# A change to a kernel

A Trainium2 kernel in raw Bass. Each change is traced through the code before it is run; then its result is given, and at the end why.

## The inputs

From the reference program:

~~~python
kernel_name = 'mk_xattn_ffn_d1_seqx_r4_da0f9e'
~~~

The reference program's inputs, by name, type and shape:

~~~text
x: float32 [2, 1024, 256]
ctx_1024: float32 [2, 77, 256]
mask_BxSxS2_ik0: int32 [2, 1024, 77]
L0_xattn_Wq: float32 [256, 256]
L0_xattn_bq: float32 [256]
L0_xattn_Wk: float32 [256, 256]
L0_xattn_bk: float32 [256]
L0_xattn_Wv: float32 [256, 256]
L0_xattn_bv: float32 [256]
L0_xattn_Wo: float32 [256, 256]
L0_xattn_bo: float32 [256]
L0_ffn_ln1_g: float32 [256]
L0_ffn_ln1_b: float32 [256]
L0_ffn_attn_w: float32 [256, 256]
L0_ffn_ln2_g: float32 [256]
L0_ffn_ln2_b: float32 [256]
L0_ffn_gate_w: float32 [8, 256]
L0_ffn_gate_proj: float32 [8, 1024, 256]
L0_ffn_up_proj: float32 [8, 1024, 256]
L0_ffn_down_proj: float32 [8, 256, 1024]
~~~

## The kernel

This version passes the check below. Parts that the changes do not touch are left out, as marked.

~~~python
from contextlib import ExitStack
import concourse.bass as bass
from concourse import mybir
F32 = mybir.dt.float32
F32R = mybir.dt.float32r
BF16 = mybir.dt.bfloat16
I32 = mybir.dt.int32
U32 = mybir.dt.uint32
ALU = mybir.AluOpType
ACT = mybir.ActivationFunctionType
AX_X = mybir.AxisListType.X
P = 128
BATCH, SEQ, D, KEYS = 2, 1024, 256, 77
HEADS, HD = 16, 16
KD = D // P
# ... lines 16 to 29 stand in the diff
BLOCKS = FULL_BLOCKS + EXPERTS - 1
USUAL_BLOCKS = FULL_BLOCKS + EXPERTS // 2
SPARE = EXPERTS - 1
# ... lines 33 to 41 left out
EPS = 1e-5
NEG = -1e9
SCALE = 1.0 / HD ** 0.5
def chunk_heads(c):
# ... lines 46 to 51 stand in the diff
    first = np.array([chunk_heads(c)[0] for c in range(CHUNKS)])
    return (head[:, :, None] == first[None, :, None] + np.arange(CHUNK_SLOTS)).astype(np.float32)
PT_ROUNDS = -(-CHUNKS // 4)
SMALL, CONSTS = 4, 8
CHUNK_SLOTS = max(chunk_heads(c)[1] for c in range(CHUNKS))
# ... lines 57 to 67 left out
def number(step):
    return step.unroll * step[0] + step[1]
LN1, XT, QK, PV, PROJ, LN2, MIX, LIST, SCATTER = range(9)
def within(tile, count):
    t = number(tile)
    return not isinstance(t, int) or 0 <= t < count
def wait_count(eng, sem, count):
    if not isinstance(count, int) or count > 0:
        eng.wait_ge(sem, count)
def wait_apart(eng, sem, count, met):
    eng.wait_ge(sem, count)
    eng.sem_inc(met, 1)
def pipeline(eng, body, count, lag, first, unroll=2, begin=0):
# ... lines 81 to 88 left out
def xattn_moe(nc, x, ctx, mask, wqT, wkT, wvT, woT, awT, gwT, columns, bv, bo, slot_rows, experts, out):
    with ExitStack() as stack:
        def sb(name, shape, dt=F32):
            return stack.enter_context(nc.sbuf_tensor(name, shape, dt))
        def sem(name):
            return stack.enter_context(nc.semaphore(name))
        z2_rows = nc.dram_tensor("z2_rows", (TOKENS + P, D), F32).ap()
        acc_rows = nc.dram_tensor("acc_rows", (TOKENS + P, D), F32).ap()
        v_rows = nc.dram_tensor("v_rows", (SCORES, BATCH * VW), F32).ap()
# ... lines 98 to 110 stand in the diff
        bv_sb = sb("bv", [P, D])
        bo_sb = sb("bo", [P, D])
        stats = sb("stats", [P, 2, 6])
        mv = [sb(f"mv{i}", [P, 2, 2]) for i in range(4)]
        var_eps = [sb(f"var_eps{i}", [P, 2]) for i in range(4)]
        rstd = [sb(f"rstd{i}", [P, 2]) for i in range(4)]
        shift = [sb(f"shift{i}", [P, 2]) for i in range(4)]
        rows = sb("rows", [P, GATHERS, D])
        xn = rows[:, 0:2, :]
        xnT = sb("xnT", [P, 2, KD, P])
        s_max = sb("s_max", [P, 2, HEADS])
        o_rec = sb("o_rec", [P, 2, HEADS])
        o_sb = sb("o_sb", [P, 2, D])
        z2 = rows[:, 2:4, :]
        tT = sb("tT", [P, 2, KD, P])
        expert_f = sb("expert_f", [P, EXPERTS])
        list_base = sb("list_base", [P, EXPERTS])
        top = sb("top", [P, 2, 8])
        top_i = sb("top_i", [P, 2, 8], U32)
        top_f = sb("top_f", [P, 2, TOPK])
        hot = sb("hot", [P, 2, TOPK, EXPERTS])
        chosen = sb("chosen", [P, 2, EXPERTS], BF16)
        before = sb("before", [P, 2, EXPERTS], BF16)
        place = sb("place", [P, 2, EXPERTS])
# ... lines 135 to 138 left out
        gap = sb("gap", [P, 2, 1])
        e2 = sb("e2", [P, 2, 1])
# ... lines 141 to 144 left out
        J = BLOCKS + 1
# ... lines 146 to 158 left out
        first = sb("first", [1, J])
# ... lines 160 to 177 left out
        y = o_sb
        tiles_only = ExitStack()
        def tile_sb(name, shape):
# ... lines 181 to 187 stand in the diff
        p_sb = tile_sb("p_sb", [P, 2, SCORES])
        pT = tile_sb("pT", [P, 2, CHUNKS, P])
        v_heads = tile_sb("v_heads", [P, HEADS, BATCH, VW])
        v_flat = tile_sb("v_flat", [P, CHUNKS, BATCH, VW])
        slots = tile_sb("slots", [P, CHUNKS, CHUNK_SLOTS])
# ... lines 193 to 195 left out
        wq_sb, wk_sb, wv_sb, wo_sb, aw_sb = (tile_sb(n, [P, KD, D]) for n in ("wq", "wk", "wv", "wo", "aw"))
        xf, z, h = (tile_sb(n, [P, 2, D]) for n in ("xf", "z", "h"))
        qT, oT, uT = (tile_sb(n, [P, 2, KD, P]) for n in ("qT", "oT", "uT"))
# ... lines 199 to 211 left out
        consts = sem("consts")
        sel_step, head_step = sem("sel_step"), sem("head_step")
        ctxT_ps, ctxT_done, k_ps, v_ps, k_done, v_done, v_out, v_in, v_split = (
            sem(n) for n in ("ctxT_ps", "ctxT_done", "k_ps", "v_ps", "k_done", "v_done", "v_out", "v_in", "v_split"))
        ceil_step, ceil_done, xb_done = sem("ceil_step"), sem("ceil_done"), sem("xb_done")
        st = [sem(f"st{i}") for i in range(4)]
        var = [sem(f"var{i}") for i in range(4)]
        eps = [sem(f"eps{i}") for i in range(4)]
        rs = [sem(f"rs{i}") for i in range(4)]
        sh = [sem(f"sh{i}") for i in range(4)]
        xn_done, xnT_ps, xnT_done, q_ps, q_done = (
            sem(n) for n in ("xn_done", "xnT_ps", "xnT_done", "q_ps", "q_done"))
        s_ps, s_done, max_done, sub_done, p_done, pT_ps, pT_done = (
            sem(n) for n in ("s_ps", "s_done", "max_done", "sub_done", "p_done", "pT_ps", "pT_done"))
        o_ps, orec_done, o_done, oT_ps, oT_done, wo_ps, x1_done = (
            sem(n) for n in ("o_ps", "orec_done", "o_done", "oT_ps", "oT_done", "wo_ps", "x1_done"))
        xf_done, z_done, uT_ps, uT_done, aw_ps, h_done, z2_done, tT_ps, tT_done, lg_ps = (
            sem(n) for n in ("xf_done", "z_done", "uT_ps", "uT_done", "aw_ps", "h_done", "z2_done",
                             "tT_ps", "tT_done", "lg_ps"))
        acc_done, acc_out = sem("acc_done"), sem("acc_out")
        z2_out = [sem(f"z2_out{i}") for i in range(2)]
        pad_out, fill_done, fill_out = sem("pad_out"), sem("fill_done"), sem("fill_out")
        top_done, topi_done, topf_done, hot_done, chosen_done, before_done, gap_done, e2_done, rank_ps = (
            sem(n) for n in ("top_done", "topi_done", "topf_done", "hot_done", "chosen_done",
                             "before_done", "gap_done", "e2_done", "rank_ps"))
        place_done, picked_done, esum_done, w1_done, pair_done = (
            sem(n) for n in ("place_done", "picked_done", "esum_done", "w1_done", "pair_done"))
# ... lines 239 to 247 left out
        dve_met, pool_met = sem("dve_met"), sem("pool_met")
# ... lines 249 to 255 left out
        def of(tensor, tile):
            return tensor[:, number(tile)]
# ... lines 258 to 331 left out
        def _(pool):
# ... lines 333 to 335 left out
            nc.gpsimd.memset(ones[:, :], 1.0).then_inc(consts, 1)
            nc.gpsimd.memset(half_neg[:, :], -0.5).then_inc(consts, 1)
            nc.gpsimd.memset(v_heads[:, :, :, HD:VW], 1.0).then_inc(consts, 1)
            nc.gpsimd.memset(before[:, 0, :], 0.0).then_inc(consts, 1)
            pool.wait_ge(sel_step, 3)
            nc.gpsimd.affine_select(out=ident[:, :], in_=ident[:, :], compare_op=ALU.not_equal, fill=1.0,
                                    base=0, pattern=[[-1, P]], channel_multiplier=1).then_inc(consts, 1)
            nc.gpsimd.affine_select(out=below[:, :], in_=below[:, :], compare_op=ALU.is_ge, fill=1.0,
# ... lines 344 to 350 stand in the diff
            nc.gpsimd.iota(tokens[:, :, :], pattern=[[P, TILES], [0, TOPK]], base=0, channel_multiplier=1).then_inc(iota_done, 1)
            nc.gpsimd.memset(fill[:, :, 1], 0).then_inc(iota_done, 1)
            nc.gpsimd.memset(zeros[:, :], 0.0).then_inc(iota_done, 1)
            def add_bias(i):
                pool.wait_ge(x_in[i], 32)
# ... lines 356 to 383 stand in the diff
                    for k in range(TOPK):
# ... lines 385 to 397 stand in the diff
                                                ALU.subtract).then_inc(sub_done, 1)
            pipeline(pool, tiles, TILES, SCATTER, SCATTER)
            def split(slot, expert):
# ... lines 401 to 403 left out
            for par in range(2):
                pool.wait_ge(listed[par], 16 * TOPK * TILES // 2)
                pool.wait_ge(z2_out[par], 16 * TILES // 2)
# ... lines 407 to 447 left out
        def _(act_e):
# ... lines 449 to 451 left out
            act_e.dma_start(slots[:, :, :], slot_rows).then_inc(small_in, 16)
# ... lines 453 to 455 left out
            act_e.wait_ge(small_in, 16 * SMALL)
            def tiles(it):
                t0, t1, t2, t3, t4, t5, t6, t7 = (back(it, lag) for lag in (LN1, XT, QK, PV, PROJ, LN2, MIX, LIST))
                def weights_out(r):
# ... lines 460 to 505 stand in the diff
            def split(slot, expert):
                for k in range(KD):
                    at, cols = k * 2 * INTER, 2 * INTER
                    nc.scalar.activation(weights(split_w, slot, SPLIT, at, cols),
                                         weights(w_raw, slot, WCOLS, at, cols), ACT.Copy).then_inc(gu_hi[k], 1)
            act_e.wait_ge(acc_out, 16 * TILES)
            act_e.wait_ge(raw_ready, 1)
# ... lines 513 to 515 left out
            def experts_(it, only=None):
# ... lines 517 to 533 left out
                if has(a):
                    act_e.wait_ge(tb_ps, number(a) + 1)
                    wait_count(act_e, tbl_done, number(a) - 1)
                    for k in range(KD):
                        nc.scalar.activation(tbT[:, a.par, k, :], bank[6][:, k * P:(k + 1) * P], ACT.Identity,
                                             bias=vecs[:, b2_c, k:k + 1], scale=vecs[:, g2_c, k:k + 1]).then_inc(tb_done, 1)
# ... lines 540 to 542 left out
        def _(dve):
            dve.wait_ge(iota_done, 6)
            nc.vector.tensor_scalar(fill[:, :, 0], fill[:, :, 0], P - 1, TOKENS, ALU.bitwise_and, ALU.bitwise_or).then_inc(fill_done, 1)
            dve.wait_ge(ctxT_ps, 1)
            nc.vector.tensor_copy(ctxT[:, :, :, :], bank[0][:, 0:KD * BATCH * KEYS]).then_inc(ctxT_done, 1)
            def norm_stats(norm, src, t):
                nc.vector.bn_stats(stats[:, t[1], :], src).then_inc(st[norm], 1)
            def norm_moments(norm, t):
                wait_apart(dve, st[norm], number(t) + 1, dve_met)
                nc.vector.bn_aggr(mv[norm][:, t[1], :], stats[:, t[1], :]).then_inc(var[norm], 1)
            def norm_shift(norm, t):
                par = t[1]
                dve.wait_ge(rs[norm], number(t) + 1)
                nc.vector.tensor_scalar(shift[norm][:, par:par + 1], mv[norm][:, par, 0:1], rstd[norm][:, par:par + 1], -1.0,
                                        ALU.mult, ALU.mult).then_inc(sh[norm], 1)
            def norm_apply(norm, dst, src, t, done):
                dve.wait_ge(rs[norm], number(t) + 1)
                nc.vector.tensor_scalar(dst, src, mv[norm][:, t[1], 0:1], rstd[norm][:, t[1]:t[1] + 1],
# ... lines 561 to 566 stand in the diff
                        if number(t0) == SCATTER:
# ... lines 568 to 621 stand in the diff
                    nc.vector.tensor_tensor(hot[:, par, :, :], expert_f[:, :].unsqueeze(1).to_broadcast([P, TOPK, EXPERTS]),
# ... lines 623 to 670 stand in the diff
                    wait_count(dve, listed[par], 16 * TOPK * t7[0])
                    weight = pair[:, par, :, :].bitcast(F32)
                    dve.wait_ge(esum_done, n)
                    nc.vector.reciprocal(weight[:, 0, 1:2], e_sum[:, par, :]).then_inc(w1_done, 1)
                    dve.wait_ge(picked_done, n)
                    with nc.allow_low_precision(reason="one of eight is not 0: a whole number under 2^24"):
                        nc.vector.tensor_reduce(pos[:, par, :], picked[:, par, :, :], AX_X, ALU.add)
# ... lines 678 to 683 stand in the diff
            dve.wait_ge(consts, CONSTS)
            dve.wait_ge(v_ps, 1)
            for b in range(BATCH):
# ... lines 687 to 703 stand in the diff
            nc.vector.tensor_scalar(ceil_f[:, :, :], mask_i, 0.0, 3e38, ALU.not_equal, ALU.mult).then_inc(ceil_step, 1)
            dve.wait_ge(ceil_step, 1)
            nc.vector.tensor_scalar(ceil_f[:, :, :], ceil_f[:, :, :], NEG / SCALE, None, ALU.add).then_inc(ceil_step, 1)
            dve.wait_ge(ceil_step, 2)
# ... lines 708 to 710 left out
            nc.vector.tensor_scalar(over[0:1, 0, :], steps[0:1, 0:TILES], float(P), None, ALU.mult).then_inc(router_const, 1)
# ... lines 712 to 807 left out
        def _(pe):
# ... lines 809 to 828 left out
            def tiles(it):
                t1, t2, t3, t4, t5, t6, t7 = (back(it, lag) for lag in (XT, QK, PV, PROJ, LN2, MIX, LIST))
                def transposed(dst, src):
                    for k in range(KD):
                        done = nc.tensor.transpose(dst[:, k * P:(k + 1) * P], src[:, k * P:(k + 1) * P], ident[:, :])
                    return done
                def row_product(dst, rows_T, w):
                    for k in range(KD):
                        done = nc.tensor.matmul(dst, rows_T[:, k, :], w[:, k, :], start=k == 0, stop=k == KD - 1)
                    return done
# ... lines 839 to 936 stand in the diff
            nc.tensor.matmul(bank[0][:, 0:EXPERTS], ones[:, :], before[:, 0, :], start=True, stop=True).then_inc(cnt_ps, 1)
            pe.wait_ge(place_done, TILES)
            pe.wait_ge(tab_done, 1)
            def three_products(dst, hi, lo, parity, at, cols, first, last):
# ... lines 941 to 953 left out
            def experts_(it, only=None):
# ... lines 955 to 980 left out
                if has(c):
# ... lines 982 to 988 left out
                    last.then_inc(y_ps, 1)
            pipeline(pe, experts_, USUAL_BLOCKS, 2, 4, GATHERS)
            blocks_behind(pe, experts_, 2)
_INS = ["x", "ctx", "mask", "wqT", "wkT", "wvT", "woT", "awT", "gwT", "columns", "bv", "bo", "slot_rows", "experts"]
def kernel(**inputs):
    import numpy as np
    import concourse.bacc as bacc
# ... lines 996 to 1010 stand in the diff
    arrays, args = {}, []
    for name in _INS:
        v = np.ascontiguousarray(laid[name])
# ... lines 1014 to 1019 left out
~~~

## The check

Each version is built for the chip and then run in the instruction-level simulator with its race detector on. The run must end, and the outputs must be finite and agree with the reference within bounds. A version can fail by a data race, a semaphore race, a deadlock, NaN or inf, wrong values, a read of memory that it has not written, or a refusal by the build. The simulator fills memory that was never written with NaN and refuses most reads of bytes that still belong to an earlier tile. The race detector takes semaphore waits and drains, with what follows from them, as order. Queue order serves between TensorE's matmuls and transposes, except in the row-tile case below; on another engine it does not order a compute instruction's write after an earlier compute instruction's read, whatever the distance. It also counts as data races, when nothing orders them, two engines on one PSUM bank and 32-partition quadrant, reads included; two matmuls from different row tiles of one tiling mode into one bank and quadrant; and two Pool instructions in which different Q7 cores both read or both write the same 16 partitions, the cores being counted from each operand's start partition. A wait on an engine's compute instruction covers its earlier compute instructions. Most reads of SBUF or PSUM bytes last written under another tensor's name are refused, padding included.

## Change 1, to the kernel above

~~~diff
--- before.py
+++ after.py
@@ -16,14 +16,16 @@
 TOKENS = BATCH * SEQ
 TILES = TOKENS // P
 HALF_HEADS = HEADS // KD
-BANK_HEADS = 512 // KEYS
+ROW_GROUPS, PAIR = 4, 2
+STRIP = P // ROW_GROUPS
+BANK_HEADS = KD * PAIR
 SCORES = HEADS * KEYS
-FULL_BANKS = HEADS // BANK_HEADS
-FULL_HEADS = FULL_BANKS * BANK_HEADS
-RANKS_AT = (HEADS - FULL_HEADS) * KEYS
+BANK_SCORES = BANK_HEADS * KEYS
+PART_BANKS = ROW_GROUPS // 2
+PART_HEADS = PART_BANKS * BANK_HEADS
 CHUNKS = -(-SCORES // P)
-LOGITS_AT = HEADS * (HD + 1)
 VW = HD + 1
+LOGITS_AT = HEADS * VW
 EXPERTS, INTER, TOPK = 8, 1024, 2
 IC = INTER // P
 FULL_BLOCKS = TOKENS * TOPK // P
@@ -46,6 +48,11 @@
     width = min(P, SCORES - c * P)
     first = c * P // KEYS
     return first, (c * P + width - 1) // KEYS - first + 1
+def head_columns():
+    import numpy as np
+    r, m, q = np.meshgrid(np.arange(ROW_GROUPS), np.arange(KD), np.arange(PAIR), indexing="ij")
+    head = (m * HALF_HEADS + r * PAIR + q).reshape(-1)
+    return (head[:, None] * HD + np.arange(HD)[None, :]).reshape(-1)
 def slot_rows():
     import numpy as np
     head = (np.arange(CHUNKS)[None, :] * P + np.arange(P)[:, None]) // KEYS
@@ -98,13 +105,14 @@
         lists = nc.dram_tensor("lists", (LIST_ROWS, 2), I32).ap()
         psum = stack.enter_context(nc.psum_tensor("psum", [P, 8, 512], F32))
         bank = [psum[:, i, :] for i in range(8)]
+        o_bank, h_bank, qx_bank, proj_bank = bank[4], bank[5][:, 0:D], bank[6], bank[7][:, 0:D]
+        ranks_ps = bank[ROW_GROUPS - 1][:, BANK_SCORES:BANK_SCORES + EXPERTS]
         ident = sb("ident", [P, P])
         below = sb("below", [P, P], BF16)
         ones = sb("ones", [P, P], BF16)
         half_neg = sb("half_neg", [P, 1])
-        head_of = sb("head_of", [P, HALF_HEADS])
-        row_i = sb("row_i", [P, HALF_HEADS], I32)
-        row_f = sb("row_f", [P, HALF_HEADS])
+        head_of = sb("head_of", [P, PAIR])
+        row_i = sb("row_i", [P, PAIR], I32)
         gw_sb = sb("gw", [P, KD, EXPERTS])
         vecs = sb("vecs", [P, 6, KD])
         bq_c, bk_c, g1_c, b1_c, g2_c, b2_c = range(6)
@@ -181,7 +189,7 @@
             return tiles_only.enter_context(nc.sbuf_tensor(name, shape, F32))
         x1_sb = tile_sb("x1_sb", [P, TILES, D])
         x_sb = tile_sb("x_sb", [P, TILES, D])
-        k_diag = tile_sb("k_diag", [P, BATCH, KD, HALF_HEADS, KEYS])
+        k_pair = tile_sb("k_pair", [P, BATCH, KD, PAIR, KEYS])
         ceil_f = tile_sb("ceil_f", [P, TILES, KEYS])
         mask_i = ceil_f[:, :, :].bitcast(I32)
         s_sb = tile_sb("s_sb", [P, 2, SCORES])
@@ -344,7 +352,7 @@
                                     base=0, pattern=[[-1, P]], channel_multiplier=1).then_inc(consts, 1)
             nc.gpsimd.affine_select(out=upto[:, :, :], in_=upto[:, :, :], compare_op=ALU.is_ge, fill=0.0,
                                     base=0, pattern=[[1, EXPERTS], [-1, EXPERTS]], channel_multiplier=0).then_inc(consts, 1)
-            nc.gpsimd.iota(row_i[:, :], pattern=[[-HD, HALF_HEADS]], base=0, channel_multiplier=1).then_inc(consts, 1)
+            nc.gpsimd.iota(row_i[:, :], pattern=[[-HD, PAIR]], base=HD, channel_multiplier=1).then_inc(consts, 1)
             nc.gpsimd.iota(expert_i[:, :], pattern=[[1, EXPERTS]], base=0, channel_multiplier=0).then_inc(iota_done, 1)
             nc.gpsimd.iota(steps_i[:, :], pattern=[[1, J]], base=0, channel_multiplier=0).then_inc(iota_done, 1)
             nc.gpsimd.iota(fill[:, :, 0], pattern=[[1, LIST_COLS]], base=0, channel_multiplier=LIST_COLS).then_inc(iota_done, 1)
@@ -356,28 +364,37 @@
                 nc.gpsimd.tensor_tensor(x1_sb[:, 4 * i:4 * i + 4, :], x_sb[:, 4 * i:4 * i + 4, :],
                                         bo_sb[:, :].unsqueeze(1).to_broadcast([P, 4, D]), ALU.add).then_inc(xb_done, 1)
             pool.wait_ge(small_in, 16 * SMALL)
-            def inverse_root(norm, t, used=None):
+            def root_ready(norm, t):
+                par = t[1]
+                wait_apart(pool, var[norm], number(t) + 1, pool_met)
+                nc.gpsimd.tensor_scalar(var_eps[norm][:, par:par + 1], mv[norm][:, par, 1:2], EPS, None, ALU.add).then_inc(eps[norm], 1)
+            def root(norm, t, used=None):
                 par = t[1]
                 if used is not None:
                     wait_count(pool, used, number(t) - 1)
-                wait_apart(pool, var[norm], number(t) + 1, pool_met)
-                nc.gpsimd.tensor_scalar(var_eps[norm][:, par:par + 1], mv[norm][:, par, 1:2], EPS, None, ALU.add).then_inc(eps[norm], 1)
                 pool.wait_ge(eps[norm], number(t) + 1)
                 nc.gpsimd.tensor_tensor(rstd[norm][:, par:par + 1], var_eps[norm][:, par:par + 1], half_neg[:, :], ALU.pow).then_inc(rs[norm], 1)
             def tiles(it):
                 t0, t2, t5, t6, t8 = (back(it, lag) for lag in (LN1, QK, LN2, MIX, SCATTER))
+                if within(t5, TILES):
+                    root_ready(1, t5)
+                    root(1, t5)
+                if within(t6, TILES):
+                    pool.wait_ge(h_done, number(t6) + 1)
+                    nc.gpsimd.tensor_tensor(of(x_sb, t6), of(x1_sb, t6), h[:, t6[1], :], ALU.add).then_inc(acc_done, 1)
+                    root_ready(3, t6)
+                    root(3, t6)
                 if within(t0, TILES):
-                    inverse_root(0, t0, xn_done)
+                    root_ready(0, t0)
+                if within(t5, TILES):
+                    root_ready(2, t5)
+                    root(2, t5, z_done)
+                if within(t0, TILES):
+                    root(0, t0, xn_done)
                     if isinstance(number(t0), int) and number(t0) < 4:
                         add_bias(number(t0))
                     if isinstance(number(t0), int) and number(t0) == SCATTER - 1:
                         pool.wait_ge(fill_out, 16)
-                if within(t5, TILES):
-                    inverse_root(1, t5)
-                if within(t6, TILES):
-                    inverse_root(3, t6)
-                if within(t5, TILES):
-                    inverse_root(2, t5, z_done)
                 if within(t8, TILES):
                     par = t8[1]
                     wait_apart(pool, pair_done, number(t8) + 1, pool_met)
@@ -385,13 +402,10 @@
                         nc.gpsimd.indirect_dma_start(
                             lists, bass.IndirectOffsetOnAxis(ap=pos[:, par, k:k + 1], axis=0),
                             pair[:, par, k, :], None, bounds_check=LIST_ROWS - 1).then_inc(listed[par], 16)
-                if within(t6, TILES):
-                    pool.wait_ge(h_done, number(t6) + 1)
-                    nc.gpsimd.tensor_tensor(of(x_sb, t6), of(x1_sb, t6), h[:, t6[1], :], ALU.add).then_inc(acc_done, 1)
                 if within(t2, TILES):
                     par = t2[1]
                     s3 = s_sb[:, par, :].rearrange("p (h k) -> p h k", h=HEADS)
-                    for part, (h0, h1) in enumerate(((0, FULL_HEADS), (FULL_HEADS, HEADS))):
+                    for part, (h0, h1) in enumerate(((0, PART_HEADS), (PART_HEADS, HEADS))):
                         pool.wait_ge(max_done, 2 * number(t2) + part + 1)
                         nc.gpsimd.tensor_tensor(s3[:, h0:h1, :], s3[:, h0:h1, :],
                                                 s_max[:, par, h0:h1].unsqueeze(2).to_broadcast([P, h1 - h0, KEYS]),
@@ -460,46 +474,44 @@
                     c0 = 4 * r
                     n = min(4, CHUNKS - c0)
                     act_e.wait_ge(pT_ps, PT_ROUNDS * number(t3) + r + 1)
-                    nc.scalar.activation(pT[:, t3[1], c0:c0 + n, :], bank[4 + r % 2][:, 0:n * P], ACT.Copy).then_inc(pT_done, 1)
+                    nc.scalar.activation(pT[:, t3[1], c0:c0 + n, :], bank[r][:, 0:n * P], ACT.Copy).then_inc(pT_done, 1)
                 def norm_apply(norm, dst, src, t, done):
                     act_e.wait_ge(sh[norm], number(t) + 1)
                     nc.scalar.activation(dst, src, ACT.Identity, bias=shift[norm][:, t[1]:t[1] + 1],
                                          scale=rstd[norm][:, t[1]:t[1] + 1]).then_inc(done, 1)
-                if within(t2, TILES):
-                    act_e.wait_ge(q_ps, number(t2) + 1)
-                    for m in range(KD):
-                        nc.scalar.activation(qT[:, t2[1], m, :], bank[6][:, m * P:(m + 1) * P], ACT.Identity,
-                                             bias=vecs[:, bq_c, m:m + 1]).then_inc(q_done, 1)
-                if within(t3, TILES):
-                    weights_out(0)
-                    weights_out(1)
                 if within(t7, TILES):
                     act_e.wait_ge(gap_done, number(t7) + 1)
                     nc.scalar.activation(e2[:, t7[1], :], gap[:, t7[1], :], ACT.Exp).then_inc(e2_done, 1)
-                if within(t5, TILES):
-                    norm_apply(2, z[:, t5[1], :], xf[:, t5[1], :], t5, z_done)
+                if within(t1, TILES):
+                    act_e.wait_ge(xnT_ps, number(t1) + 1)
+                    nc.scalar.activation(xnT[:, t1[1], :, :], qx_bank[:, 0:D], ACT.Copy).then_inc(xnT_done, 1)
                 if within(t4, TILES):
                     act_e.wait_ge(oT_ps, number(t4) + 1)
-                    nc.scalar.activation(oT[:, t4[1], :, :], bank[7][:, 0:D], ACT.Copy).then_inc(oT_done, 1)
-                if within(t1, TILES):
-                    act_e.wait_ge(xnT_ps, number(t1) + 1)
-                    nc.scalar.activation(xnT[:, t1[1], :, :], bank[6][:, 0:D], ACT.Copy).then_inc(xnT_done, 1)
-                if within(t3, TILES):
-                    weights_out(2)
+                    nc.scalar.activation(oT[:, t4[1], :, :], proj_bank, ACT.Copy).then_inc(oT_done, 1)
+                if within(t5, TILES):
+                    norm_apply(2, z[:, t5[1], :], xf[:, t5[1], :], t5, z_done)
                 if within(t6, TILES):
                     act_e.wait_ge(tT_ps, number(t6) + 1)
                     for k in range(KD):
-                        nc.scalar.activation(tT[:, t6[1], k, :], bank[3][:, k * P:(k + 1) * P], ACT.Identity,
+                        nc.scalar.activation(tT[:, t6[1], k, :], o_bank[:, k * P:(k + 1) * P], ACT.Identity,
                                              bias=vecs[:, b2_c, k:k + 1], scale=vecs[:, g2_c, k:k + 1]).then_inc(tT_done, 1)
                 if within(t5, TILES):
                     act_e.wait_ge(uT_ps, number(t5) + 1)
                     for k in range(KD):
-                        nc.scalar.activation(uT[:, t5[1], k, :], bank[5][:, k * P:(k + 1) * P], ACT.Identity,
+                        nc.scalar.activation(uT[:, t5[1], k, :], h_bank[:, k * P:(k + 1) * P], ACT.Identity,
                                              bias=vecs[:, b1_c, k:k + 1], scale=vecs[:, g1_c, k:k + 1]).then_inc(uT_done, 1)
+                if within(t3, TILES):
+                    for r in range(PT_ROUNDS):
+                        weights_out(r)
                 if within(t0, TILES):
                     norm_apply(0, xn[:, t0[1], :], of(x_sb, t0), t0, xn_done)
+                if within(t1, TILES):
+                    act_e.wait_ge(q_ps, number(t1) + 1)
+                    for m in range(KD):
+                        nc.scalar.activation(qT[:, t1[1], m, :], qx_bank[:, m * P:(m + 1) * P], ACT.Identity,
+                                             bias=vecs[:, bq_c, m:m + 1]).then_inc(q_done, 1)
                 if within(t2, TILES):
-                    for part, (c0, c1) in enumerate(((0, FULL_HEADS * KEYS), (FULL_HEADS * KEYS, SCORES))):
+                    for part, (c0, c1) in enumerate(((0, PART_HEADS * KEYS), (PART_HEADS * KEYS, SCORES))):
                         act_e.wait_ge(sub_done, 2 * number(t2) + part + 1)
                         nc.scalar.activation(p_sb[:, t2[1], c0:c1], s_sb[:, t2[1], c0:c1], ACT.Exp, scale=SCALE).then_inc(p_done, 1)
             pipeline(act_e, tiles, TILES, LIST, SCATTER)
@@ -561,6 +573,22 @@
                                         ALU.subtract, ALU.mult).then_inc(done, 1)
             def tiles(it):
                 t0, t2, t4, t5, t6, t7 = (back(it, lag) for lag in (LN1, QK, PROJ, LN2, MIX, LIST))
+                def scores_out(part):
+                    g0, g1 = part * PART_BANKS, (part + 1) * PART_BANKS
+                    s3 = s_sb[:, t2[1], g0 * BANK_SCORES:g1 * BANK_SCORES].rearrange("p (g s k) -> p g s k", g=PART_BANKS, s=BANK_HEADS)
+                    nc.vector.tensor_tensor(
+                        s3, psum[:, g0:g1, 0:BANK_SCORES].rearrange("p g (s k) -> p g s k", s=BANK_HEADS),
+                        of(ceil_f, t2).unsqueeze(1).unsqueeze(1).to_broadcast([P, PART_BANKS, BANK_HEADS, KEYS]), ALU.min).then_inc(s_done, 1)
+                def maxima(part):
+                    h0, h1 = part * PART_HEADS, (part + 1) * PART_HEADS
+                    s3 = s_sb[:, t2[1], :].rearrange("p (h k) -> p h k", h=HEADS)
+                    dve.wait_ge(s_done, 2 * number(t2) + part + 1)
+                    nc.vector.reduce_max(s_max[:, t2[1], h0:h1], s3[:, h0:h1, :], AX_X).then_inc(max_done, 1)
+                if within(t5, TILES):
+                    if isinstance(number(t5), int) and number(t5) == 0:
+                        dve.wait_ge(xb_done, 4)
+                    dve.wait_ge(wo_ps, number(t5) + 1)
+                    nc.vector.tensor_tensor(of(x1_sb, t5), proj_bank, of(x1_sb, t5), ALU.add).then_inc(x1_done, 1)
                 if within(t0, TILES):
                     if isinstance(number(t0), int):
                         dve.wait_ge(x_in[number(t0) // 4], 32)
@@ -568,54 +596,19 @@
                             dve.wait_ge(x_in[3], 32)
                     norm_stats(0, of(x_sb, t0), t0)
                 if within(t5, TILES):
-                    if isinstance(number(t5), int) and number(t5) == 0:
-                        dve.wait_ge(xb_done, 4)
-                    dve.wait_ge(wo_ps, number(t5) + 1)
-                    nc.vector.tensor_tensor(of(x1_sb, t5), bank[7][:, 0:D], of(x1_sb, t5), ALU.add).then_inc(x1_done, 1)
-                if within(t0, TILES):
-                    norm_moments(0, t0)
-                if within(t5, TILES):
                     wait_apart(dve, x1_done, number(t5) + 1, dve_met)
                     norm_stats(1, of(x1_sb, t5), t5)
-                    norm_moments(1, t5)
-                if within(t0, TILES):
-                    norm_shift(0, t0)
                 if within(t6, TILES):
                     dve.wait_ge(aw_ps, number(t6) + 1)
                     wait_count(dve, acc_done, number(t6) - 1)
-                    nc.vector.tensor_tensor(h[:, t6[1], :], bank[5][:, 0:D], xf[:, t6[1], :], ALU.add).then_inc(h_done, 1)
+                    nc.vector.tensor_tensor(h[:, t6[1], :], h_bank, xf[:, t6[1], :], ALU.add).then_inc(h_done, 1)
+                if within(t5, TILES):
+                    norm_moments(1, t5)
+                if within(t6, TILES):
                     dve.wait_ge(h_done, number(t6) + 1)
                     norm_stats(3, h[:, t6[1], :], t6)
-                    norm_moments(3, t6)
-                if within(t4, TILES):
-                    par = t4[1]
-                    dve.wait_ge(o_ps, number(t4) + 1)
-                    o3 = bank[3][:, 0:HEADS * VW].rearrange("p (h v) -> p h v", h=HEADS)
-                    nc.vector.reciprocal(o_rec[:, par, :], o3[:, :, HD]).then_inc(orec_done, 1)
-                if within(t5, TILES):
-                    norm_apply(1, xf[:, t5[1], :], of(x1_sb, t5), t5, xf_done)
-                if within(t4, TILES):
-                    dve.wait_ge(orec_done, number(t4) + 1)
-                    nc.vector.tensor_tensor(o_sb[:, t4[1], :].rearrange("p (h d) -> p h d", h=HEADS), o3[:, :, 0:HD],
-                                            o_rec[:, t4[1], :].unsqueeze(2).to_broadcast([P, HEADS, HD]), ALU.mult).then_inc(o_done, 1)
-                if within(t5, TILES):
-                    dve.wait_ge(xf_done, number(t5) + 1)
-                    norm_stats(2, xf[:, t5[1], :], t5)
                 if within(t7, TILES):
                     par, n = t7[1], number(t7) + 1
-                    logits = bank[3][:, LOGITS_AT:LOGITS_AT + EXPERTS]
-                    wait_apart(dve, lg_ps, n, dve_met)
-                    nc.vector.max(top[:, par, :], logits).then_inc(top_done, 1)
-                if within(t5, TILES):
-                    norm_moments(2, t5)
-                if within(t7, TILES):
-                    wait_apart(dve, top_done, n, dve_met)
-                    nc.vector.max_index(top_i[:, par, :], top[:, par, :], logits).then_inc(topi_done, 1)
-                    nc.vector.tensor_tensor(gap[:, par, :], top[:, par, 1:2], top[:, par, 0:1], ALU.subtract).then_inc(gap_done, 1)
-                if within(t6, TILES):
-                    wait_count(dve, z2_out[t6[1]], 16 * t6[0])
-                    norm_apply(3, z2[:, t6[1], :], h[:, t6[1], :], t6, z2_done)
-                if within(t7, TILES):
                     dve.wait_ge(topi_done, n)
                     nc.vector.tensor_copy(top_f[:, par, :], top_i[:, par, 0:TOPK]).then_inc(topf_done, 1)
                     dve.wait_ge(topf_done, n)
@@ -623,48 +616,46 @@
                                             top_f[:, par, :].unsqueeze(2).to_broadcast([P, TOPK, EXPERTS]), ALU.is_equal).then_inc(hot_done, 1)
                     dve.wait_ge(hot_done, n)
                     nc.vector.tensor_tensor(chosen[:, par, :], hot[:, par, 0, :], hot[:, par, 1, :], ALU.add).then_inc(chosen_done, 1)
-                if within(t5, TILES):
-                    norm_shift(2, t5)
-                if within(t7, TILES):
                     dve.wait_ge(chosen_done, n)
                     nc.vector.tensor_tensor(before[:, 1 - par, :], before[:, par, :], chosen[:, par, :], ALU.add).then_inc(before_done, 1)
-                def scores_out(part):
-                    s3 = s_sb[:, t2[1], :].rearrange("p (h k) -> p h k", h=HEADS)
-                    if part == 0:
-                        nc.vector.tensor_tensor(
-                            s3[:, 0:FULL_HEADS, :].rearrange("p (g s) k -> p g s k", g=FULL_BANKS),
-                            psum[:, 0:FULL_BANKS, 0:BANK_HEADS * KEYS].rearrange("p g (s k) -> p g s k", s=BANK_HEADS),
-                            of(ceil_f, t2).unsqueeze(1).unsqueeze(1).to_broadcast([P, FULL_BANKS, BANK_HEADS, KEYS]), ALU.min).then_inc(s_done, 1)
-                    else:
-                        rest = HEADS - FULL_HEADS
-                        nc.vector.tensor_tensor(
-                            s3[:, FULL_HEADS:HEADS, :], psum[:, FULL_BANKS, 0:rest * KEYS].rearrange("p (s k) -> p s k", s=rest),
-                            of(ceil_f, t2).unsqueeze(1).to_broadcast([P, rest, KEYS]), ALU.min).then_inc(s_done, 1)
-                def maxima(part):
-                    h0, h1 = ((0, FULL_HEADS), (FULL_HEADS, HEADS))[part]
-                    s3 = s_sb[:, t2[1], :].rearrange("p (h k) -> p h k", h=HEADS)
-                    dve.wait_ge(s_done, 2 * number(t2) + part + 1)
-                    nc.vector.reduce_max(s_max[:, t2[1], h0:h1], s3[:, h0:h1, :], AX_X).then_inc(max_done, 1)
+                if within(t5, TILES):
+                    norm_apply(1, xf[:, t5[1], :], of(x1_sb, t5), t5, xf_done)
+                if within(t6, TILES):
+                    norm_moments(3, t6)
+                if within(t0, TILES):
+                    norm_moments(0, t0)
+                if within(t5, TILES):
+                    dve.wait_ge(xf_done, number(t5) + 1)
+                    norm_stats(2, xf[:, t5[1], :], t5)
+                if within(t4, TILES):
+                    par = t4[1]
+                    dve.wait_ge(o_ps, number(t4) + 1)
+                    o3 = o_bank[:, 0:HEADS * VW].rearrange("p (h v) -> p h v", h=HEADS)
+                    nc.vector.reciprocal(o_rec[:, par, :], o3[:, :, HD]).then_inc(orec_done, 1)
+                if within(t5, TILES):
+                    norm_moments(2, t5)
+                if within(t4, TILES):
+                    dve.wait_ge(orec_done, number(t4) + 1)
+                    nc.vector.tensor_tensor(o_sb[:, t4[1], :].rearrange("p (h d) -> p h d", h=HEADS), o3[:, :, 0:HD],
+                                            o_rec[:, t4[1], :].unsqueeze(2).to_broadcast([P, HEADS, HD]), ALU.mult).then_inc(o_done, 1)
+                if within(t6, TILES):
+                    wait_count(dve, z2_out[t6[1]], 16 * t6[0])
+                    norm_apply(3, z2[:, t6[1], :], h[:, t6[1], :], t6, z2_done)
                 if within(t2, TILES):
-                    dve.wait_ge(s_ps, 2 * number(t2) + 1)
+                    dve.wait_ge(s_ps, number(t2) + 1)
                     wait_count(dve, p_done, 2 * number(t2) - 2)
                     scores_out(0)
+                if within(t5, TILES):
+                    norm_shift(2, t5)
                 if within(t2, TILES):
+                    scores_out(1)
                     maxima(0)
-                if within(t2, TILES):
-                    dve.wait_ge(s_ps, 2 * number(t2) + 2)
-                    if within(t7, TILES):
-                        dve.wait_ge(rank_ps, n)
-                    scores_out(1)
+                    maxima(1)
                 if within(t7, TILES):
-                    par = t7[1]
                     dve.wait_ge(rank_ps, n)
-                    nc.vector.tensor_tensor(place[:, par, :], bank[FULL_BANKS][:, RANKS_AT:RANKS_AT + EXPERTS], list_base[:, :], ALU.add).then_inc(place_done, 1)
+                    nc.vector.tensor_tensor(place[:, par, :], ranks_ps, list_base[:, :], ALU.add).then_inc(place_done, 1)
                     dve.wait_ge(e2_done, n)
                     nc.vector.tensor_scalar(e_sum[:, par, :], e2[:, par, :], 1.0, None, ALU.add).then_inc(esum_done, 1)
-                if within(t2, TILES):
-                    maxima(1)
-                if within(t7, TILES):
                     dve.wait_ge(place_done, n)
                     nc.vector.tensor_tensor(picked[:, par, :, :], hot[:, par, :, :],
                                             place[:, par, :].unsqueeze(1).to_broadcast([P, TOPK, EXPERTS]), ALU.mult).then_inc(picked_done, 1)
@@ -678,6 +669,16 @@
                     nc.vector.tensor_copy(pair[:, par, :, 0], of(tokens, t7))
                     dve.wait_ge(w1_done, n)
                     nc.vector.tensor_tensor(weight[:, 1, 1:2], weight[:, 0, 1:2], e2[:, par, :], ALU.mult).then_inc(pair_done, 1)
+                if within(t0, TILES):
+                    norm_shift(0, t0)
+                if within(t6, TILES):
+                    pick, m = t6[1], number(t6) + 1
+                    logits = o_bank[:, LOGITS_AT:LOGITS_AT + EXPERTS]
+                    wait_apart(dve, lg_ps, m, dve_met)
+                    nc.vector.max(top[:, pick, :], logits).then_inc(top_done, 1)
+                    wait_apart(dve, top_done, m, dve_met)
+                    nc.vector.max_index(top_i[:, pick, :], top[:, pick, :], logits).then_inc(topi_done, 1)
+                    nc.vector.tensor_tensor(gap[:, pick, :], top[:, pick, 1:2], top[:, pick, 0:1], ALU.subtract).then_inc(gap_done, 1)
             for i in range(QK):
                 tiles(Step(0, i, 2))
             dve.wait_ge(small_in, 16 * SMALL)
@@ -687,17 +688,14 @@
                 nc.vector.tensor_tensor(v_heads[0:KEYS, :, b, 0:HD],
                                         bank[2 + b][0:KEYS, 0:D].rearrange("p (h d) -> p h d", h=HEADS),
                                         bv_sb[0:KEYS, :].rearrange("p (h d) -> p h d", h=HEADS), ALU.add).then_inc(v_done, 1)
-            nc.vector.tensor_copy(row_f[:, :], row_i[:, :]).then_inc(head_step, 1)
+            nc.vector.tensor_scalar(row_i[:, :], row_i[:, :], HD.bit_length() - 1, 1, ALU.logical_shift_right, ALU.bitwise_and).then_inc(head_step, 1)
             dve.wait_ge(head_step, 1)
-            nc.vector.tensor_scalar(head_of[:, :], row_f[:, :], float(HD), None, ALU.is_lt).then_inc(head_step, 1)
-            nc.vector.tensor_scalar(row_f[:, :], row_f[:, :], 0.0, None, ALU.is_ge).then_inc(head_step, 1)
-            dve.wait_ge(head_step, 3)
-            nc.vector.tensor_tensor(head_of[:, :], head_of[:, :], row_f[:, :], ALU.mult).then_inc(head_step, 1)
-            dve.wait_ge(head_step, 4)
+            nc.vector.tensor_copy(head_of[:, :], row_i[:, :]).then_inc(head_step, 1)
+            dve.wait_ge(head_step, 2)
             dve.wait_ge(k_ps, 1)
             for m in range(KD):
-                for q in range(HALF_HEADS):
-                    nc.vector.tensor_scalar(k_diag[:, :, m, q, :],
+                for q in range(PAIR):
+                    nc.vector.tensor_scalar(k_pair[:, :, m, q, :],
                                             bank[1][:, m * BATCH * KEYS:(m + 1) * BATCH * KEYS].rearrange("p (b k) -> p b k", b=BATCH),
                                             vecs[:, bk_c, m:m + 1], head_of[:, q:q + 1], ALU.add, ALU.mult).then_inc(k_done, 1)
             dve.wait_ge(mask_in, 32)
@@ -839,98 +837,92 @@
                 def weights_T(r):
                     for c in range(4 * r, min(4 * r + 4, CHUNKS)):
                         w = min(P, SCORES - c * P)
-                        done = nc.tensor.transpose(bank[4 + r % 2][0:w, (c - 4 * r) * P:(c - 4 * r + 1) * P],
+                        done = nc.tensor.transpose(bank[r][0:w, (c - 4 * r) * P:(c - 4 * r + 1) * P],
                                                    p_sb[:, t3[1], c * P:c * P + w], ident[:, :])
                     return done
                 def weighted_values(c0, c1):
                     for c in range(c0, c1):
                         w = min(P, SCORES - c * P)
                         first, heads = chunk_heads(c)
-                        done = nc.tensor.matmul(bank[3][:, first * VW:(first + heads) * VW], pT[0:w, t3[1], c, :],
+                        done = nc.tensor.matmul(o_bank[:, first * VW:(first + heads) * VW], pT[0:w, t3[1], c, :],
                                                 v_chunks[0:w, c, t3[1], 0:heads, :].rearrange("p s v -> p (s v)"),
                                                 start=c == 0, stop=c == CHUNKS - 1, skip_group_check=True)
                     return done
-                if within(t2, TILES):
-                    pe.wait_ge(xnT_done, number(t2) + 1)
-                    for m in range(KD):
-                        for k in range(KD):
-                            last = nc.tensor.matmul(bank[6][:, m * P:(m + 1) * P], wq_sb[:, k, m * P:(m + 1) * P],
-                                                    xnT[:, t2[1], k, :], start=k == 0, stop=k == KD - 1)
-                    last.then_inc(q_ps, 1)
-                if within(t3, TILES):
-                    pe.wait_ge(p_done, 2 * number(t3) + 2)
-                    wait_count(pe, pT_done, PT_ROUNDS * number(t3))
-                    weights_T(0).then_inc(pT_ps, 1)
-                    if within(t6, TILES):
-                        pe.wait_ge(h_done, number(t6) + 1)
-                    weights_T(1).then_inc(pT_ps, 1)
+                if within(t1, TILES):
+                    pe.wait_ge(xn_done, number(t1) + 1)
+                    wait_count(pe, q_done, KD * number(t1))
+                    transposed(qx_bank, xn[:, t1[1], :]).then_inc(xnT_ps, 1)
                 if within(t2, TILES):
                     n, par = number(t2), t2[1]
                     if isinstance(n, int) and n == 0:
-                        pe.wait_ge(k_done, HEADS)
-                        pe.wait_ge(ceil_step, 2)
-                    pe.wait_ge(q_done, KD * (n + 1))
-                    wait_count(pe, s_done, 2 * n)
+                        pe.wait_ge(k_done, KD * PAIR)
+                        pe.wait_ge(v_done, BATCH)
                     if within(t7, TILES):
                         wait_count(pe, place_done, number(t7))
-                    for g in range(-(-HEADS // BANK_HEADS)):
-                        for m in range(KD):
-                            h0 = max(g * BANK_HEADS, m * HALF_HEADS)
-                            h1 = min((g + 1) * BANK_HEADS, (m + 1) * HALF_HEADS, HEADS)
-                            if h0 < h1:
-                                last = nc.tensor.matmul(
-                                    bank[g][:, (h0 - g * BANK_HEADS) * KEYS:(h1 - g * BANK_HEADS) * KEYS], qT[:, par, m, :],
-                                    k_diag[:, par, m, h0 - m * HALF_HEADS:h1 - m * HALF_HEADS, :].rearrange("p q k -> p (q k)"),
-                                    start=True, stop=True)
-                        if g >= FULL_BANKS - 1:
-                            last.then_inc(s_ps, 1)
+                    wait_count(pe, s_done, 2 * n)
+                    wait_count(pe, pT_done, PT_ROUNDS * (n - 1))
+                    for m in range(KD):
+                        pe.wait_ge(q_done, KD * n + m + 1)
+                        for r in range(ROW_GROUPS):
+                            last = nc.tensor.matmul(bank[r][:, m * PAIR * KEYS:(m + 1) * PAIR * KEYS],
+                                                    qT[r * STRIP:(r + 1) * STRIP, par, m, :],
+                                                    k_pair[r * STRIP:(r + 1) * STRIP, par, m, :, :].rearrange("p q k -> p (q k)"),
+                                                    start=True, stop=True)
+                    last.then_inc(s_ps, 1)
                 if within(t4, TILES):
                     pe.wait_ge(o_done, number(t4) + 1)
                     wait_count(pe, x1_done, number(t4))
-                    transposed(bank[7], o_sb[:, t4[1], :]).then_inc(oT_ps, 1)
+                    transposed(proj_bank, o_sb[:, t4[1], :]).then_inc(oT_ps, 1)
+                if within(t1, TILES):
+                    pe.wait_ge(xnT_done, number(t1) + 1)
+                    for m in range(KD):
+                        for k in range(KD):
+                            last = nc.tensor.matmul(qx_bank[:, m * P:(m + 1) * P], wq_sb[:, k, m * P:(m + 1) * P],
+                                                    xnT[:, t1[1], k, :], start=k == 0, stop=k == KD - 1)
+                    last.then_inc(q_ps, 1)
+                if within(t6, TILES):
+                    pe.wait_ge(z2_done, number(t6) + 1)
+                    wait_count(pe, topi_done, number(t6))
+                    transposed(o_bank, z2[:, t6[1], :]).then_inc(tT_ps, 1)
+                if within(t4, TILES):
+                    pe.wait_ge(oT_done, number(t4) + 1)
+                    row_product(proj_bank, oT[:, t4[1], :, :], wo_sb).then_inc(wo_ps, 1)
+                if within(t5, TILES):
+                    pe.wait_ge(z_done, number(t5) + 1)
+                    wait_count(pe, h_done, number(t5))
+                    transposed(h_bank, z[:, t5[1], :]).then_inc(uT_ps, 1)
                 if within(t7, TILES):
                     par = t7[1]
                     pe.wait_ge(chosen_done, number(t7) + 1)
-                    ranks = bank[FULL_BANKS][:, RANKS_AT:RANKS_AT + EXPERTS]
-                    if not within(t2, TILES):
-                        wait_count(pe, place_done, number(t7))
-                        pe.wait_ge(s_done, 2 * TILES)
-                    nc.tensor.matmul(ranks, below[:, :], chosen[:, par, :], start=True, stop=False)
-                    nc.tensor.matmul(ranks, ones[:, :], before[:, par, :], start=False, stop=True).then_inc(rank_ps, 1)
-                if within(t1, TILES):
-                    pe.wait_ge(xn_done, number(t1) + 1)
-                    transposed(bank[6], xn[:, t1[1], :]).then_inc(xnT_ps, 1)
+                    wait_count(pe, place_done, number(t7))
+                    if within(t2, TILES):
+                        pe.wait_ge(s_done, 2 * number(t2) + 2)
+                    nc.tensor.matmul(ranks_ps, below[:, :], chosen[:, par, :], start=True, stop=False)
+                    nc.tensor.matmul(ranks_ps, ones[:, :], before[:, par, :], start=False, stop=True).then_inc(rank_ps, 1)
                 if within(t3, TILES):
-                    pe.wait_ge(pT_done, PT_ROUNDS * number(t3) + 1)
-                    weights_T(2).then_inc(pT_ps, 1)
-                if within(t6, TILES):
-                    pe.wait_ge(z2_done, number(t6) + 1)
-                    if within(t7, TILES):
-                        pe.wait_ge(topi_done, number(t7) + 1)
-                    transposed(bank[3], z2[:, t6[1], :]).then_inc(tT_ps, 1)
-                if within(t4, TILES):
-                    pe.wait_ge(oT_done, number(t4) + 1)
-                    row_product(bank[7][:, 0:D], oT[:, t4[1], :, :], wo_sb).then_inc(wo_ps, 1)
-                if within(t5, TILES):
-                    pe.wait_ge(z_done, number(t5) + 1)
-                    wait_count(pe, h_done, number(t5))
-                    if within(t3, TILES):
-                        pe.wait_ge(pT_done, PT_ROUNDS * number(t3) + 2)
-                    transposed(bank[5], z[:, t5[1], :]).then_inc(uT_ps, 1)
+                    pe.wait_ge(p_done, 2 * number(t3) + 2)
+                    if within(t2, TILES):
+                        pe.wait_ge(s_done, 2 * number(t2) + 2)
+                    weights_T(0).then_inc(pT_ps, 1)
                 if within(t6, TILES):
                     pe.wait_ge(tT_done, KD * (number(t6) + 1))
-                    row_product(bank[3][:, LOGITS_AT:LOGITS_AT + EXPERTS], tT[:, t6[1], :, :], gw_sb).then_inc(lg_ps, 1)
+                    row_product(o_bank[:, LOGITS_AT:LOGITS_AT + EXPERTS], tT[:, t6[1], :, :], gw_sb).then_inc(lg_ps, 1)
                 if within(t3, TILES):
+                    weights_T(1).then_inc(pT_ps, 1)
+                if within(t5, TILES):
+                    pe.wait_ge(uT_done, KD * (number(t5) + 1))
+                    row_product(h_bank, uT[:, t5[1], :, :], aw_sb).then_inc(aw_ps, 1)
+                if within(t3, TILES):
+                    weights_T(2).then_inc(pT_ps, 1)
                     n, par = number(t3), t3[1]
                     if isinstance(n, int) and n == 0:
                         pe.wait_ge(v_split, 2 * BATCH)
+                    if within(t6, TILES):
+                        pe.wait_ge(topi_done, number(t6) + 1)
+                    pe.wait_ge(pT_done, PT_ROUNDS * n + 2)
+                    weighted_values(0, 2 * 4)
                     pe.wait_ge(pT_done, PT_ROUNDS * (n + 1))
-                    weighted_values(0, CHUNKS // 2)
-                if within(t5, TILES):
-                    pe.wait_ge(uT_done, KD * (number(t5) + 1))
-                    row_product(bank[5][:, 0:D], uT[:, t5[1], :, :], aw_sb).then_inc(aw_ps, 1)
-                if within(t3, TILES):
-                    weighted_values(CHUNKS // 2, CHUNKS).then_inc(o_ps, 1)
+                    weighted_values(2 * 4, CHUNKS).then_inc(o_ps, 1)
             pipeline(pe, tiles, TILES, LIST, SCATTER)
             pe.wait_ge(s_done, 2 * TILES)
             pe.wait_ge(before_done, TILES)
@@ -996,15 +988,16 @@
     from concourse.bass_utils import run_bass_kernel_spmd
     a = {k: np.asarray(v) for k, v in inputs.items()}
     per_column = ["L0_xattn_bq", "L0_xattn_bk", "L0_ffn_ln1_g", "L0_ffn_ln1_b", "L0_ffn_ln2_g", "L0_ffn_ln2_b"]
+    by_strip = head_columns()
     gate_up = np.stack([a["L0_ffn_gate_proj"], a["L0_ffn_up_proj"]], axis=1)
     gate_up = gate_up.reshape(EXPERTS, 2, INTER, KD, P).transpose(0, 4, 3, 1, 2).reshape(EXPERTS, P, KD * 2 * INTER)
     down = a["L0_ffn_down_proj"].reshape(EXPERTS, D, IC, P).transpose(0, 3, 2, 1).reshape(EXPERTS, P, IC * D)
     laid = {
         "x": a["x"], "ctx": a["ctx_1024"], "mask": a["mask_BxSxS2_ik0"],
-        "wqT": a["L0_xattn_Wq"].T, "wkT": a["L0_xattn_Wk"].T, "wvT": a["L0_xattn_Wv"].T,
-        "woT": a["L0_xattn_Wo"].T, "awT": a["L0_ffn_attn_w"].T, "gwT": a["L0_ffn_gate_w"].T,
+        "wqT": a["L0_xattn_Wq"].T, "wkT": a["L0_xattn_Wk"].T, "wvT": a["L0_xattn_Wv"].T[:, by_strip],
+        "woT": a["L0_xattn_Wo"].T[by_strip, :], "awT": a["L0_ffn_attn_w"].T, "gwT": a["L0_ffn_gate_w"].T,
         "columns": np.stack([a[n].reshape(KD, P).T for n in per_column], axis=1),
-        "bv": a["L0_xattn_bv"], "bo": a["L0_xattn_bo"], "slot_rows": slot_rows(),
+        "bv": a["L0_xattn_bv"][by_strip], "bo": a["L0_xattn_bo"], "slot_rows": slot_rows(),
         "experts": np.concatenate([gate_up, down], axis=2),
     }
     nc = bacc.Bacc("TRN2", target_bir_lowering=False, num_devices=1)
~~~

### Trace

1. The hunks in order.
   - Constants: 4 row groups, PAIR 2, STRIP 32, BANK_HEADS 4, BANK_SCORES 308, PART_HEADS 8. LOGITS_AT stays 272.
   - `head_columns` gives the permuted head order (r, m, q).
   - Bank names: o_bank 4, h_bank 5, qx_bank 6, proj_bank 7, `ranks_ps` in bank 3 at columns 308 to 316. `head_of` and `row_i` shrink to [P, 2]; `row_f` goes.
   - `k_diag` becomes `k_pair`; the `row_i` iota gets base 16.
   - Pool: `inverse_root` is split and its order changes; the accumulator add moves earlier; the subtract uses new halves.
   - ACT: order and bank numbers change; the q copy moves to lag XT.
   - DVE: statistics, scores, top-k and shifts are reordered; top-k moves from t7 to t6.
   - DVE setup: mask made with a shift and an AND; `k_done` now counts 4.
   - PE: scores become four 32-row matmuls per m; all blocks and waits are reordered.
   - Host: wvT columns, bv and woT rows are permuted.

2. Head layout. `row_i` holds p - 16q + 16. After a right shift by 4 and AND 1, q=0 gives 1 where p>>4 is even, and q=1 where it is odd. In strip r, rows 32r to 32r+31 hold local heads 2r and 2r+1, so `k_pair[.., q, ..]` keeps head 2r+q. Bank r, slot m*2+q holds head m*8+2r+q, which is exactly the order of `head_columns`. V, bv and the rows of woT follow the same order. `consts` still gets eight increments.

3. Row tiles and banks. Do different row tiles meet in one bank? Row tile r writes only `bank[r]`, for m=0 and m=1 at columns 0 to 153 and 154 to 307. The operands start at partitions 0, 32, 64 and 96, which the Trainium skill (TensorE) gives as legal tile positions. Both m groups have `start=True`, but each is one matmul on its own columns, so the cleared bits cost nothing.

4. First use of banks 0 to 3. The removed `ceil_step` wait also covered the V reads of banks 2 and 3. `pe.wait_ge(v_done, BATCH)` now covers those, and `k_done` >= 4 covers bank 1. DVE itself waits `ceil_step` 2.

5. Reuse of banks 0 to 3 in a middle trip i=8: t2=6, t3=5, t7=1. Scores wait `s_done` 12, `pT_done` 3*5=15 (tiles 0 to 4) and `place_done` 1. Ranks wait `s_done` 14 before entering bank 3. Weights round 0 waits `s_done` 14 before entering bank 0; rounds 1 and 2 follow it in the queue. The accesses are ordered.

6. Bank 4. The z2 transpose comes after `o_done` for t4 and after `topi_done` number(t6). The logits wait `tT_done`. Weighted values wait `topi_done` number(t6)+1, then pT counts. Each DVE or ACT read ends before the next TensorE write. Banks 5, 6 and 7 have `h_done`/`uT_done`, `q_done`/`xnT_done` and `x1_done`/`oT_done`.

7. Deadlock? In one trip, DVE reaches `o_done`, then `z2_done` (needs Pool's `rs[3]`, produced after `var[3]`), then waits `s_ps`. PE issues scores before waiting `o_done`. DVE then gives `sh[2]`, so ACT makes z and PE the uT transpose. Ranks need `chosen_done` and `s_done`, both before DVE waits `rank_ps`. `lg_ps` is DVE's last wait, and `e2` needs `gap_done` from the previous DVE trip. Pool consumes var 1, 3, 0, 2 in the order DVE produces them. No cycle appears.

8. Shared statistics buffer. `stats = sb("stats", [P, 2, 6])` has two slots for all four norms, and `norm_stats` writes `stats[:, t[1], :]`. The DVE order in a trip is now `norm_stats(0, .., t0)`, `norm_stats(1, .., t5)`, `norm_moments(1, t5)`, `norm_stats(3, .., t6)`, `norm_apply(1..)`, `norm_moments(3, t6)`, `norm_moments(0, t0)`. Do two live sets share a slot? t0 has lag 0 and t6 has lag 6, with unroll 2, so both have the same t[1].

9. By hand, taking trip 6: t0=6 (slot 0), t5=1 (slot 1), t6=0 (slot 0).
   - `norm_stats(0)` puts the statistics of x tile 6 into slot 0.
   - `norm_stats(1)` uses slot 1, harmless.
   - `norm_stats(3)` puts the statistics of h tile 0 into slot 0.
   - `norm_moments(3)` reads slot 0 correctly.
   - `norm_moments(0)` reads slot 0 too and gets h tile 0.

   Its wait `st[0]` >= 7 is already met, so nothing objects. Before the change, `norm_moments(0, t0)` stood before every later write of that slot. In trips 0 to 5 t6 is outside, so tiles 0 to 5 are right. Trip 7 repeats it in slot 1 (t0=7, t6=1), and trip 15 ends it (t0=15, t6=9): tiles 6 to 15, ten of sixteen, get the mean and variance of another tensor.

10. Would the detector report this first? The second write to slot 0 follows `dve.wait_ge(h_done, ..)`, whose producer was issued after `norm_stats(0)`, so that wait covers the first write. The read by `norm_moments(0)` comes after the wait on `st[3]` made by `norm_moments(3)`. Write to write and write to read are both ordered. For the next trip's writes, the wait on `s_done` in `maxima` covers the earlier `bn_aggr` reads. `norm_stats(2)` waits `xf_done`, issued after `norm_moments(1)`. It is an ordered overwrite, silent, with finite data.

11. Consequence. `mv[0]` and `rstd[0]` of tiles 6 to 15 feed `shift[0]` and `xn`, hence q, the softmax weights, x1, and then the expert choice in the router. The mean and scale belong to a different row's h, so q is off by a row-dependent shift and factor. The softmax may damp it, but top-2 routing can flip on near ties. The size of the check's bounds is not printed; this is the only reason for doubt.

12. Remaining places. `qT` written at lag XT overwrites the slot of tile t1-2, whose scores are finished, since ACT waited `sub_done` for that tile in the previous trip. `before[1 - par]` was read by the previous ranks, and DVE waited `rank_ps` then. `gap` and `e2` alternate slots behind `e2_done` and `gap_done`. Nothing further fails.

13. Weighing. The overwritten norm 0 statistics are met on every schedule from trip 6 on, while races, waits and layout close. The forecast is a completed run with finite but wrong numbers, unless the bounds are loose enough to hide an attention query normalised with foreign moments.

Verdict before the run: it gives wrong values (chance of passing: 9 in 100).

### Result

The version read memory that it had not written, or went out of bounds.

~~~text
RuntimeError: Attempt to read data for sbuf tensor e2 (id: 53) accessed memory that's uninitialized
~~~

## Trying a fix

The message says a read of `e2` met bytes never written. On DVE the early t7 block sets `par = t7[1]`, then the t4 block sets `par = t4[1]`. The change deleted the later t7 block's own `par = t7[1]`. Lags 7 and 4 differ in parity: in trip 7, t7=0 and t4=3, so ACT writes `e2[:, 0, :]` and DVE, after `e2_done` >= 1, reads `e2[:, 1, :]`. `place`, `hot` and `pair` take the wrong slot too. A repair must restore the t7 parity after the t4 block; doing so where `place` is written covers every later use. Separately, step 9's overwrite remains: `norm_moments(0, t0)` must precede `norm_stats(3, ..)`, and precede the `h_done` producer so that wait covers its read.

~~~diff
--- before.py
+++ after.py
@@ -599,4 +599,6 @@
                     wait_apart(dve, x1_done, number(t5) + 1, dve_met)
                     norm_stats(1, of(x1_sb, t5), t5)
+                if within(t0, TILES):
+                    norm_moments(0, t0)
                 if within(t6, TILES):
                     dve.wait_ge(aw_ps, number(t6) + 1)
@@ -623,6 +625,4 @@
                 if within(t6, TILES):
                     norm_moments(3, t6)
-                if within(t0, TILES):
-                    norm_moments(0, t0)
                 if within(t5, TILES):
                     dve.wait_ge(xf_done, number(t5) + 1)
@@ -654,4 +654,5 @@
                 if within(t7, TILES):
                     dve.wait_ge(rank_ps, n)
+                    par = t7[1]
                     nc.vector.tensor_tensor(place[:, par, :], ranks_ps, list_base[:, :], ALU.add).then_inc(place_done, 1)
                     dve.wait_ge(e2_done, n)
~~~

The restored `par` makes DVE read the `e2` slot that ACT has just written, and matches `hot` and `place` to their tile. The moved `bn_aggr` reads slot 0 before h's statistics replace it; `h_done`, issued later, orders that overwrite. Its own `st[0]` wait covers old `mv[0]` reads on DVE, and `rs[0]` covers Pool's. No count or space changes. The remaining risk is a later race that the early stop hid. Chance of passing: 77 in 100.

The patched version passed the check.

The pass confirms that the restored `par` cures the fault; the patched version was not run on a chip. No run tested the move of `norm_moments(0, t0)` alone, so that hunk is not proven. It gives up the change's place for it after `norm_moments(3, t6)`, so DVE now waits on `st[0]` before the `h` add. The reused name could also be mended in the `t4` block, with a name of its own like `pick`. Nor is the place of `norm_moments(0, t0)` forced: a statistics tensor of its own for norm 0 would also remove step 9's overwrite. The definitions of `Step` and `back` are not printed; the parities of `t7[1]` and `t4[1]` are read from the lags, `number` and the two slots of each tensor.

## Why change 1 failed

The rule comes from the code: a Python name holds its last assignment, and a semaphore wait orders a write before a read without choosing the slot that is read. Before the change, a second `par = t7[1]` opened the block with `place`.

A chip would be harmed too (not run): Pool scatters with `par = t8[1]`, and in trips 8 to 19 `e2` gives another tile's value, so routing weights would be wrong.

The trace in hindsight. Step 12 went wrong: "`gap` and `e2` alternate slots behind `e2_done` and `gap_done`." It named the semaphores and the alternating slots but never looked up the index: it took for granted that the `par` in DVE's `e2[:, par, :]` was the parity of `t7`. The diff prints the removed `par = t7[1]`, the moved `par = t4[1]` above it, and the reads after it. Step 12's "Nothing further fails" and step 13's "a completed run" fall with it. Step 7's "`lg_ps` is DVE's last wait" is inexact, since the wait on DVE's own `top_done` follows it; its conclusion on deadlock does not depend on that.

Steps 8 and 9 stand as a reading of the code. The first run does not show that fault, because the refusal came before any output was compared; its effect on the outputs was not run by itself. The patched version does not have it: `norm_moments(0, t0)` stands before `norm_stats(3, ..)` there.

To carry over. When a change moves or merges conditional blocks that share a Python name such as `par`, find the last assignment before each use and work out the slot for the first trip in which both blocks run.
